# A change to a kernel

A Trainium2 kernel in Tile. Each change is traced through the code before it is run; then its result is given, and at the end why.

## The inputs

From the reference program:

~~~python
kernel_name = 'mk_adj_preln_d4_adj_256_5be0ea'
~~~

The reference program's inputs, by name, type and shape:

~~~text
x: float32 [4096, 256]
adj: int32 [4096, 4096]
L0_gnn_W: float32 [256, 256]
L0_gnn_a: float32 [4, 128]
L1_gnn_W: float32 [256, 256]
L1_gnn_a: float32 [512, 1]
L2_gnn_weights: float32 [4, 256, 64]
L2_gnn_biases: float32 [4, 64]
L2_gnn_phis: float32 [4, 128, 1]
L3_gnn_Wq: float32 [256, 256]
L3_gnn_bq: float32 [256]
L3_gnn_Wk: float32 [256, 256]
L3_gnn_bk: float32 [256]
L3_gnn_Wv: float32 [256, 256]
L3_gnn_bv: float32 [256]
~~~

## The kernel

This version passes the check below. Parts that the changes do not touch are left out, as marked.

~~~python
from contextlib import ExitStack
import concourse.bass as bass
import concourse.tile as tile
from concourse import mybir
from concourse.bass import ts
from concourse.masks import make_identity
from concourse._compat import with_exitstack
F32 = mybir.dt.float32
F16 = mybir.dt.float16
BF16 = mybir.dt.bfloat16
I32 = mybir.dt.int32
AF = mybir.ActivationFunctionType
ALU = mybir.AluOpType
AX = mybir.AxisListType
PSUM = bass.MemoryType.PSUM
DRAM = bass.MemoryType.DRAM
P = 128
D = 256
KC = D // P
IB = 512
SUB = IB // P
JG = 4
EPS = 1e-5
NEG = -(2.0**100)
TO_L3 = 1e4 * 2.0**-100
LAG = 3
U32 = mybir.dt.uint32
F8 = mybir.dt.float8e4
CH = 256
TOPK = 24
CAPS = [
# ... lines 32 to 34 left out
MARK = 8192.0
FAR = -1e30
W = 264
WL = W + TOPK
ORDER = [b for k in range(16) for b in (k, 31 - k)]
FIRST = [31, 30, 29, 28, 0] + [b for k in range(1, 14) for b in (28 - k, k)] + [14]
RING = 36 * 512
AT_ONCE = 8
EARLY = 6
OWN = 2 * D + 12
ROW = OWN + TOPK + 4
RAW = 8
AHEAD = 4
BOUND = 4900.0
class Sparse:
    def __init__(self, ctx, tc, x, adj, out):
        self.ctx, self.tc, self.nc = ctx, tc, tc.nc
        self.x_in, self.adj, self.out = x, adj, out
        self.n = x.shape[0]
        self.nt = self.n // P
    def run(self, w0, a0, w1, a1, w2, b2, phi2, wq, bq, wk, bk, wv, bv):
        tc, nc = self.tc, self.nc
        with ExitStack() as ctx:
            const = self.const = ctx.enter_context(tc.tile_pool(name="s_const", bufs=1))
            self.dram = ctx.enter_context(tc.tile_pool(name="s_dram", bufs=1, space=DRAM))
            self.work = ctx.enter_context(tc.tile_pool(name="s_work", bufs=1))
            nc.scalar.preload_act_table_set("natural_log_exp_and_others")
            E = mybir.EngineType
            with tc.manual_schedule(engines={E.PE, E.DVE, E.Activation, E.SP}):
                self.given = (w1, a1, w2, b2, phi2, wq, bq, wk, bk, wv, bv)
                self.lists(w0, a0)
            return self.layers()
    def constants(self):
        nc, const = self.nc, self.const
        self.ident = const.tile([P, P], F32, name="s_ident")
        make_identity(nc, self.ident)
        self.ident_bf = const.tile([P, P], BF16, name="s_ident_bf")
        nc.vector.tensor_copy(self.ident_bf, self.ident)
        self.mark = const.tile([P, P], BF16, name="s_mark")
        nc.vector.tensor_scalar(self.mark, self.ident, MARK, None, ALU.mult)
        self.below = const.tile([P, P], BF16, name="s_below")
        ones = self.ones = const.tile([P, P], BF16, name="s_ones")
        nc.vector.memset(ones, 1.0)
        nc.vector.memset(self.below, -1.0)
        nc.gpsimd.affine_select(
            out=self.below, in_=self.below, pattern=[[-1, P]], compare_op=ALU.is_ge, fill=0.0,
            base=0, channel_multiplier=1,
        )
        self.eps = const.tile([P, 1], F32, name="s_eps")
        nc.vector.memset(self.eps, EPS)
    def load_w(self, name, w):
        w_sb = self.const.tile([P, KC, D], F32, name=f"s_w_{name}")
        if len(w.shape) == 3:
            for c in range(KC):
                self.nc.sync.dma_start(
                    out=w_sb[:, c, :].rearrange("p (h f) -> p h f", h=4),
                    in_=w[:, ts(c, P), :].rearrange("h p f -> p h f"),
                )
        else:
            self.nc.sync.dma_start(out=w_sb, in_=w.rearrange("(c p) f -> p c f", p=P))
        return w_sb
    def extended(self, name, w, a, H, bias=None):
        nc, const = self.nc, self.const
        per = D // H
        we = const.tile([P, KC, W], F32, name=f"s_we_{name}")
        nc.gpsimd.memset(we[:, :, D:W], 0.0)
        if len(w.shape) == 3:
            for c in range(KC):
# ... lines 103 to 108 left out
        ab = self.work.tile([P, 2, H, per], F32, name=f"s_a_{name}", tag="ab", bufs=2)
# ... lines 110 to 113 left out
        be = None
        rows = [(we[:, c, :]) for c in range(KC)]
        if bias is not None:
            be = const.tile([P, W], F32, name=f"s_be_{name}")
# ... lines 118 to 122 left out
        for i, r in enumerate(rows):
            if i and H == 4:
                yield
            for k, at in ((1, D), (0, D + H)):
                pr = self.work.tile([P, H, per], F32, name=f"s_wa_{name}_{i}_{k}", tag="wa")
# ... lines 128 to 132 left out
    def weights(self):
        nc, const = self.nc, self.const
        w1, a1, w2, b2, phi2, wq, bq, wk, bk, wv, bv = self.given
        second = self.extended("l1", w1, a1, 1)
        next(second)
        yield
        third = self.extended("l2", w2, phi2, 4, bias=b2)
        next(third)
        self.we1, _ = next(second)
        yield
        for made in third:
            yield
        self.we2, self.be2 = made
        self.wq = self.load_w("q", wq)
        self.wkv = const.tile([P, KC, 2 * D], F32, name="s_wkv")
        nc.sync.dma_start(out=self.wkv[:, :, 0:D], in_=wk.rearrange("(c p) f -> p c f", p=P))
        nc.sync.dma_start(out=self.wkv[:, :, D:], in_=wv.rearrange("(c p) f -> p c f", p=P))
        self.bqkv = const.tile([P, 3 * D], F32, name="s_bqkv")
        for k, v in enumerate((bq, bk, bv)):
            nc.sync.dma_start(
                out=self.bqkv[:, ts(k, D)],
                in_=v.rearrange("(o d) -> o d", o=1).partition_broadcast(P),
            )
        yield
    def tables(self):
        nc = self.nc
        self.tab = []
        for l in range(3):
            t = self.dram.tile([self.n + 1, WL if l == 1 else W], F32, name=f"s_tab{l}")
            self.tab.append(t)
        self.tab.append(self.dram.tile([self.n + 1, 2 * D], F32, name="s_tab3"))
        self.placed = self.dram.tile([self.n, ROW], F32, name="s_placed")
        raw = lambda name: self.pool.tile([P, self.n // 4], F32, name=name, tag="raw", bufs=RAW)
        none = raw("s_none")[0:1, : 2 * D]
# ... lines 167 to 175 left out
    def lists(self, w0, a0):
        tc, nc, nt, n = self.tc, self.nc, self.nt, self.n
        self.ok = self.const.tile([P, 8], F32, name="s_ok")
        nc.vector.memset(self.ok, 1.0)
        with ExitStack() as ctx:
            self.pool = ctx.enter_context(tc.tile_pool(name="s_scan", bufs=2))
            self.pacc = ctx.enter_context(tc.tile_pool(name="s_macc", bufs=4, space=PSUM))
            self.pp = ctx.enter_context(tc.tile_pool(name="s_mp", bufs=3, space=PSUM))
            self.pe = ctx.enter_context(tc.tile_pool(name="s_me", bufs=1, space=PSUM))
            self.top = self.pool.tile([P, nt, TOPK], F32, name="s_top", bufs=1)
            self.sums = self.pool.tile([P, nt, 4], F32, name="s_sums", bufs=1)
            self.keep = self.pool.tile([P, nt, ROW], F32, name="s_keep", bufs=1)
            self.ids = self.keep[:, :, OWN:].bitcast(U32)
            self.scan(w0, a0)
    def scan(self, w0, a0):
        nc, nt, n = self.nc, self.nt, self.n
        halves, groups = 2 * nt, nt // 4
        raw, low = {}, {}
        state = {"load": 0, "cast": 0}
        def load(upto):
            while state["load"] < min(upto, 4 * nt):
                q = state["load"]
                raw[q] = self.pool.tile([P, n // 4], I32, name=f"s_raw_{q}", tag="raw", bufs=RAW)
                nc.sync.dma_start(
                    out=raw[q], in_=self.adj[ts(q // 4, P), ts(q % 4, n // 4)]
                )
                state["load"] += 1
        def cast(upto):
            while state["cast"] < min(upto, 4 * nt):
                q = state["cast"]
                r, h = divmod(q, 4)
                if h == 0:
                    low[r] = self.pool.tile([P, n], F8, name=f"s_low_{r}", tag="low", bufs=5)
                nc.scalar.activation(
                    low[r][:, ts(h, n // 4)], raw.pop(q), AF.Copy, saturate=False,
                    accum_out=self.sums[:, r, h : h + 1],
                )
                state["cast"] += 1
        self.ident = self.const.tile([P, P], F32, name="s_ident")
        make_identity(nc, self.ident)
        self.eps = self.const.tile([P, 1], F32, name="s_eps")
        nc.vector.memset(self.eps, EPS)
        xl = lambda g: self.keep[:, 4 * g : 4 * (g + 1), 0:D]
        bring = lambda g: nc.sync.dma_start(
            out=xl(g),
            in_=self.x_in[4 * g * P : 4 * (g + 1) * P, :].rearrange("(t p) d -> p t d", p=P),
        )
        norms, scale = {}, {}
        def stats(g, k):
            if k == 0:
                norms[g] = self.norms_of(self.pool, xl(g), 4, f"t{g}")
            next(norms[g])
        def scaled(g):
            scale[g] = next(norms[g])
        bring(0)
        first = self.extended("l0", w0, a0, 4)
        next(first)
        self.tables()
        load(4)
# ... lines 235 to 237 left out
        for k in range(4):
            stats(0, k)
        next(norms[0])
        scaled(0)
        *_, (self.we0, _) = first
        cast(2)
        self.constants()
        for g in range(1, 3):
            for k in range(4):
                stats(g, k)
            next(norms[g])
            scaled(g)
            cast(2 * g + 2)
        later = self.weights()
        next(later)
        todo = {e: {} for e in ("act", "pe", "dve", "pool")}
        def plan(engine, at, *work):
            todo[engine].setdefault(at, []).extend(work)
        def run(engine, at):
            for work in todo[engine].pop(at, ()):
                work()
        def table(u):
            rn = scale[u // 2]
            h = self.pool.tile([P, 2, D], F32, name=f"s_h_t{u}", tag="h", bufs=2)
            for k in range(2):
                i = 2 * (u % 2) + k
                nc.scalar.activation(
                    h[:, k, :], self.keep[:, 2 * u + k, 0:D], AF.Relu,
                    bias=rn[:, 4 + i : 5 + i], scale=rn[:, i : i + 1],
                )
            yield
            pt = self.pp.tile([P, IB], F32, tag="ps", name=f"s_pt_t{u}")
# ... lines 270 to 273 left out
            ht = self.pool.tile([P, 2, KC, P], F32, name=f"s_ht_t{u}", tag="ht", bufs=2)
# ... lines 275 to 280 left out
            yield
        for u in range(2 * groups):
            stages = table(u)
            step = lambda stages=stages: next(stages)
            for engine, after in (("act", 0), ("pe", 1), ("act", 2), ("pe", 4), ("act", 5)):
                plan(engine, 2 * u + after, step)
        for g in range(3, groups):
            begin = 4 * (g - 3)
            for k in range(4):
                plan("dve", begin + k, lambda g=g, k=k: stats(g, k))
            plan("act", begin + 6, lambda g=g: next(norms[g]))
            plan("dve", begin + 8, lambda g=g: scaled(g))
        for r in range(nt):
            plan("pool", 8 * (r + 1), lambda r=r: self.number(r))
        whole, last = [], 0
        for j in range(nt // 2):
            begin = max(4 * (10 + j), 4 * (4 * j + 4))
            stages = self.early(j)
            step = lambda stages=stages: next(stages)
            plan("pool", begin, step)
            last = max(last + 13 if j else begin + 24, begin + 17)
            plan("dve", last, step)
            for k in range(3):
                plan("dve", last + 2 + k, step)
            for k in range(EARLY + 1):
                plan("pe", last + 6 + 2 * k, step)
            plan("act", last + 2 * EARLY + 8, step)
            whole.append(last + 2 * EARLY + 8)
        counted = 4 * (halves - 7)
        sorting = self.sort()
        plan("pe", counted, lambda: next(sorting))
        plan("dve", counted + 1, lambda: next(sorting))
        placed = 0
        end = max(whole)
        for at in range(end + 1):
            t, s = divmod(at, 4)
            r, half = divmod(t, 2)
            if s == 0:
                g = t - 3
                if 0 <= g < groups:
# ... lines 321 to 325 left out
                    )
                if t + 3 < groups:
                    bring(t + 3)
                if 2 <= t < 7:
                    next(later, None)
            if s in (0, 2):
                load(state["cast"] + RAW)
                cast(2 * t + 4 + min(10, max(0, t - 8)) + s // 2 + 1)
            run("act", at)
            run("pe", at)
            if t < halves:
                if s == 0 and half == 0:
                    cand = self.pool.tile(
                        [P, n // CH, 8], F32, name=f"s_cand_{r}", tag="cand", bufs=2
                    )
                self.marks(r, 4 * half + s, low[r], cand)
                if s == 3 and half == 1:
                    self.merge(r, cand)
            run("dve", at)
            run("pool", at)
            if t > halves - 6 and t not in (halves - 4, halves):
                upto = min(placed + (2 if s % 2 else 1), 12 if t < halves else nt)
                while placed < upto and whole[placed // 2] < at:
                    self.to_place(placed)
                    placed += 1
# ... lines 351 to 354 left out
    def constants(self):
        nc, const, pool = self.nc, self.const, self.pool
        nt, n = self.nt, self.n
        self.ident_bf = const.tile([P, P], BF16, name="s_ident_bf")
        nc.vector.tensor_copy(self.ident_bf, self.ident)
        self.mark = const.tile([P, P], BF16, name="s_mark")
        nc.vector.tensor_scalar(self.mark, self.ident, MARK, None, ALU.mult)
        G = n // IB
        of = [self.ident[:, k : k + 1] for k in range(3)]
        either = pool.tile([P, 2], F32, name="s_either", bufs=1)
        nc.vector.tensor_tensor(either[:, 0:1], of[0], of[1], ALU.add)
        nc.vector.tensor_scalar(either[:, 1:2], of[1], float(CH), None, ALU.mult)
        place = pool.tile([P, 2, CH], F32, name="s_place", bufs=1)
        nc.gpsimd.iota(
            place, pattern=[[0, 2], [-1, CH]], base=CH, channel_multiplier=0,
            allow_small_or_imprecise_dtypes=True,
        )
        places = self.places = const.tile([P, IB], BF16, name="s_places")
        halves = places.rearrange("p (k c) -> p k c", k=2)
        nc.vector.tensor_scalar(place, place, of[0], of[2], ALU.mult, ALU.add)
        nc.vector.tensor_scalar(halves[:, 0, :], place[:, 0, :], either[:, 1:2], None, ALU.add)
        nc.vector.tensor_copy(halves[:, 1, :], place[:, 1, :])
        tall = pool.tile([P, G], F32, name="s_tall", bufs=1)
        nc.gpsimd.iota(
            tall, pattern=[[-IB, G]], base=n - IB, channel_multiplier=0,
            allow_small_or_imprecise_dtypes=True,
        )
        short = pool.tile([P, G], F32, name="s_short", bufs=1)
        nc.vector.tensor_scalar(short, tall, of[2], either[:, 0:1], ALU.mult, ALU.add)
        stands = self.stands = const.tile([P, G, P], BF16, name="s_stands")
        nc.vector.tensor_copy(stands, short.unsqueeze(2).to_broadcast([P, G, P]))
        nc.gpsimd.memset(self.ids, n)
        own = pool.tile([P, nt], F32, name="s_own", bufs=1)
        nc.gpsimd.iota(
            own, pattern=[[P, nt]], base=0, channel_multiplier=1,
            allow_small_or_imprecise_dtypes=True,
        )
        nc.gpsimd.tensor_copy(self.ids[:, :, TOPK], own)
        self.below = const.tile([P, P], BF16, name="s_below")
        ones = self.ones = const.tile([P, P], BF16, name="s_ones")
        nc.gpsimd.memset(ones, 1.0)
        nc.gpsimd.memset(self.below, -1.0)
        nc.gpsimd.affine_select(
            out=self.below, in_=self.below, pattern=[[-1, P]], compare_op=ALU.is_ge, fill=0.0,
            base=0, channel_multiplier=1,
        )
    def marks(self, r, g, lo, cand):
        nc = self.nc
        pt = self.pacc.tile([P, IB], F32, tag="acc", name=f"s_pt_{r}_{g}")
        nc.tensor.matmul(pt, lhsT=self.mark, rhs=lo[:, ts(g, IB)], start=True, stop=False)
        if g == r // SUB:
            nc.tensor.matmul(
                pt[:, ts(r % SUB, P)], lhsT=self.ident_bf, rhs=self.mark, start=False, stop=False
            )
        nc.tensor.matmul(pt, lhsT=self.stands[:, g, :], rhs=self.places, start=False, stop=True)
        for k in range(IB // CH):
            nc.vector.max(out=cand[:, g * (IB // CH) + k, :], in_=pt[:, ts(k, CH)])
    def merge(self, r, cand):
        nc = self.nc
        v = cand.rearrange("p c e -> p (c e)")
        for k in range(TOPK // 8):
            m = self.top[:, r, ts(k, 8)]
            nc.vector.max(out=m, in_=v)
            if k + 1 < TOPK // 8:
                nc.vector.match_replace(out=v, in_to_replace=m, in_values=v, imm_value=0.0)
    def number(self, r):
        nc, n = self.nc, self.n
        ids = self.pool.tile([P, TOPK - 1], F32, name=f"s_ids_{r}", tag="ids")
        self.in_turn(
            nc.gpsimd.tensor_scalar(ids, self.top[:, r, 1:], MARK, MARK + n, ALU.max, ALU.min)
        )
        self.in_turn(
            nc.gpsimd.tensor_scalar(
                self.ids[:, r, 0 : TOPK - 1], ids, -1.0, MARK + n, ALU.mult, ALU.add
            )
        )
    def early(self, j):
        nc, pool = self.nc, self.pool
        E, H = EARLY, 4
        two = self.keep[:, 2 * j : 2 * j + 2, :]
        g = pool.tile([P, 2, E, W], F32, name=f"s_g_{j}", tag="g", bufs=3)
        for u in range(2):
            for k in range(E):
                self.fetched = self.in_turn(
                    self.fetch(g[:, u, k, :], self.tab[0], self.ids[:, 2 * j + u, k : k + 1])
                )
        yield
        most, src, tot = (two[:, :, 2 * D + k * H : 2 * D + (k + 1) * H] for k in range(3))
        e = pool.tile([P, 2, E + 1, H], F32, name=f"s_ee_{j}", tag="ee", bufs=2)
        nc.vector.tensor_tensor(e[:, :, E, :], most, src, ALU.add)
        nc.vector.tensor_tensor(
            e[:, :, :E, :], g[:, :, :, D : D + H],
            src.unsqueeze(2).to_broadcast([P, 2, E, H]), ALU.add,
        )
        nc.vector.scalar_tensor_tensor(e, e, 0.2, e, ALU.mult, ALU.max)
        by_head = e.rearrange("p u k h -> p u h k")
        nc.vector.tensor_reduce(most, by_head, AX.X, ALU.max)
        nc.vector.tensor_tensor(
            by_head, by_head, most.unsqueeze(3).to_broadcast([P, 2, H, E + 1]), ALU.subtract
        )
        p = self.pe.tile([P, 2, E + 1, H], F32, name=f"s_pe_{j}", tag="p", bufs=1)
        nc.scalar.activation(p, e, AF.Exp)
        yield
        nc.vector.tensor_reduce(tot, p.rearrange("p u k h -> p u h k"), AX.X, ALU.add)
        me = pool.tile([P, 2, D], F32, name=f"s_mee_{j}", tag="mee", bufs=2)
        nc.vector.tensor_tensor(
            me.rearrange("p u (h d) -> p u h d", h=H),
            two[:, :, D : 2 * D].rearrange("p u (h d) -> p u h d", h=H),
            p[:, :, E, :].unsqueeze(3).to_broadcast([P, 2, H, D // H]), ALU.mult,
        )
        for u in range(2):
            yield
            v = g[:, u, :, 0:D].rearrange("p k (h d) -> p k h d", h=H)
            nc.vector.tensor_tensor(
                v, v, p[:, u, 0:E, :].unsqueeze(3).to_broadcast([P, E, H, D // H]), ALU.mult
            )
        yield
        acc = self.pp.tile([P, IB], F32, name=f"s_ae_{j}", tag="ps")
        acc = acc.rearrange("p (u d) -> p u d", u=2)
        nc.tensor.matmul(acc, lhsT=self.ident, rhs=me, start=True, stop=False)
        yield
        for k in range(E):
            nc.tensor.matmul(
                acc, lhsT=self.ident, rhs=g[:, :, k, 0:D], start=False, stop=(k == E - 1)
            )
            yield
        nc.scalar.copy(two[:, :, D : 2 * D], acc)
        yield
    def norms_of(self, pool, x, m, name):
        nc = self.nc
        mv = pool.tile([P, m, 2], F32, name=f"s_mv_{name}", tag="mv", bufs=2)
        for k in range(m):
            st = pool.tile([P, 6], F32, name=f"s_st_{name}_{k}", tag="st", bufs=3)
            nc.vector.bn_stats(st, x[:, k, :] if m > 1 else x)
            nc.vector.bn_aggr(mv[:, k, :], st)
            if m > 1:
                yield None
        y = pool.tile([P, 3, m], F32, name=f"s_y_{name}", tag="y", bufs=2)
        nc.scalar.activation(y[:, 0, :], mv[:, :, 1], AF.Ln, bias=self.eps)
        nc.vector.tensor_scalar(y[:, 2, :], mv[:, :, 1], EPS, -0.5, ALU.add, ALU.mult)
        nc.scalar.activation(y[:, 1, :], y[:, 0, :], AF.Exp, scale=-0.5)
        yield None
        nc.vector.tensor_tensor(y[:, 0, :], y[:, 1, :], y[:, 1, :], ALU.mult)
        nc.vector.tensor_tensor(y[:, 0, :], y[:, 0, :], y[:, 2, :], ALU.mult)
        rn = pool.tile([P, 2 * m], F32, name=f"s_rn_{name}", tag="rn", bufs=2)
        nc.vector.scalar_tensor_tensor(
            rn[:, 0:m], y[:, 0, :], 1.5, y[:, 1, :], ALU.add, ALU.mult
        )
        nc.vector.scalar_tensor_tensor(
            rn[:, m:], mv[:, :, 0], -1.0, rn[:, 0:m], ALU.mult, ALU.mult
        )
        yield rn
    def sort(self):
        nc, nt = self.nc, self.nt
        lst = self.pool
        wide = lambda name: lst.tile([P, self.n // 4], F32, name=name, tag="raw", bufs=RAW)
        edges = self.edges = lst.tile([P, nt], F32, name="s_edges", bufs=1)
        nc.vector.tensor_reduce(edges, self.sums, AX.X, ALU.add)
        deg = lst.tile([P, nt], F32, name="s_deg", bufs=1)
        nc.vector.tensor_scalar(deg, edges, -1.0, float(TOPK), ALU.add, ALU.min)
        nc.vector.tensor_scalar(deg, deg, 0.0, None, ALU.max)
        Q = TOPK + 1
        num = lst.tile([P, Q], F32, name="s_num", bufs=1)
# ... lines 518 to 523 left out
        hot = lst.tile([P, Q, nt], BF16, name="s_hot", bufs=1)
# ... lines 525 to 530 left out
        total = [self.pp.tile([P, IB], F32, tag="ps", name=f"s_total{a}") for a, _ in parts]
        rank = [self.pacc.tile([P, IB], F32, tag="acc", name=f"s_rank{a}") for a, _ in parts]
# ... lines 533 to 549 left out
        posf = lst.tile([P, nt], F32, name="s_posf", bufs=1)
        nc.vector.tensor_reduce(posf, place.rearrange("p (q t) -> p t q", q=Q), AX.X, ALU.add)
        self.pos = lst.tile([P, nt], U32, name="s_pos", bufs=1)
# ... lines 553 to 555 left out
    def to_place(self, t):
        nc, tc = self.nc, self.tc
        i = nc.gpsimd.indirect_dma_start(
            out=self.placed[:, :],
            out_offset=bass.IndirectOffsetOnAxis(ap=self.pos[:, t : t + 1], axis=0),
            in_=self.keep[:, t, :], in_offset=None,
        )
        tc.add_manual_dep(
            i.ins, self.fetched.ins.name,
            mybir.DependencyInfo(mybir.DependencyClass.NoSync, mybir.DependencyReason.SCHED_ONLY),
            reason="turn",
        )
        tc.declare_no_dep(i.ins, group="placed", reason="places differ")
        tc.add_to_no_dep_group("placed", i.ins)
        self.sent.append(i.ins)
    def checks(self):
        nc, nt, ok, top, lst = self.nc, self.nt, self.ok, self.top, self.pool
        lim = lst.tile([P, TOPK], F32, name="s_lim", bufs=1)
# ... lines 574 to 577 left out
        over = lst.tile([P, TOPK], F32, name="s_over", bufs=1)
        nc.vector.tensor_tensor(over, self.ran[:, 0:TOPK, nt - 1], lim, ALU.is_le)
        nc.vector.tensor_reduce(ok[:, 3:4], over, AX.X, ALU.min)
        some = lst.tile([P, self.n // 4], F32, name="s_some", tag="raw", bufs=RAW)
        some = some[:, : nt * TOPK].rearrange("p (t k) -> p t k", t=nt)
        nc.vector.tensor_scalar(some, top, MARK, None, ALU.is_gt)
        have = lst.tile([P, nt], F32, name="s_have", bufs=1)
# ... lines 585 to 591 left out
    def reload(self):
        nc, tc, nt, n = self.nc, self.tc, self.nt, self.n
        by_place = self.placed.rearrange("(b p) k -> p b k", p=P)
        near = self.near = self.big.tile([P, nt, 32], U32, name="s_near")
        for a, b in ((0, 2), (nt - 2, nt), (2, nt - 2)):
# ... lines 597 to 600 left out
            if a == 0:
                for i in self.sent:
                    tc.add_manual_dep(
# ... lines 604 to 611 left out
        self.own_f = self.big.tile([P, nt], F32, name="s_own_f")
        nc.vector.tensor_copy(self.own_f, near[:, :, TOPK])
        where = self.big.tile([P, nt], F32, name="s_place_of")
# ... lines 615 to 619 left out
        self.away = self.big.tile([P, nt, TOPK], F32, name="s_away")
# ... lines 621 to 623 left out
    def normed(self, pool, xt, name, into=None):
        stages = self.norms_of(pool, xt, 1, name)
        next(stages)
        yield None
        rn = next(stages)
        h = into
        if h is None:
            h = pool.tile([P, D], F32, name=f"s_h_{name}", tag="h", bufs=2)
        self.nc.scalar.activation(h, xt, AF.Relu, bias=rn[:, 1:2], scale=rn[:, 0:1])
        yield h
    def turned(self, pool, h, name):
        nc = self.nc
        ht = pool.tile([P, KC, P], F32, name=f"s_ht_{name}", tag="ht", bufs=3)
        pt = self.pp.tile([P, IB], F32, tag="ps", name=f"s_pht_{name}")
        for c in range(KC):
            nc.tensor.transpose(pt[:, ts(c, P)], h[:, ts(c, P)], self.ident)
        yield None
        nc.scalar.copy(ht, pt[:, : KC * P].rearrange("p (c r) -> p c r", c=KC))
        yield ht
    def times(self, ht, w, width, name):
        ps = self.pp.tile([P, IB], F32, tag="ps", name=f"s_ps_{name}")
        for c in range(KC):
            self.nc.tensor.matmul(
                ps[:, :width], lhsT=ht[:, c, :], rhs=w[:, c, :],
                start=(c == 0), stop=(c == KC - 1),
            )
        return ps[:, :width]
    def fetch(self, out, table, idx):
        return self.nc.gpsimd.indirect_dma_start(
            out=out, out_offset=None, in_=table[:, :],
            in_offset=bass.IndirectOffsetOnAxis(ap=idx, axis=0),
        )
    def in_turn(self, i):
        self.tc.keep_in_program_order(i)
        return i
    def send(self, table, idx, in_):
        self.nc.gpsimd.indirect_dma_start(
            out=table[:, :], out_offset=bass.IndirectOffsetOnAxis(ap=idx, axis=0),
            in_=in_, in_offset=None,
        )
    def own(self, b):
        return self.near[:, b, TOPK : TOPK + 1]
    def layers(self):
        tc, nc, nt = self.tc, self.nc, self.nt
        with ExitStack() as ctx:
            big = self.big = ctx.enter_context(tc.tile_pool(name="s_big", bufs=1))
            self.pool = ctx.enter_context(tc.tile_pool(name="s_main", bufs=2))
            self.pacc = ctx.enter_context(tc.tile_pool(name="s_pacc", bufs=4, space=PSUM))
            shares = ctx.enter_context(tc.tile_pool(name="s_pe", bufs=1, space=PSUM))
            self.pp = ctx.enter_context(tc.tile_pool(name="s_pp", bufs=3, space=PSUM))
            self.turns = 0
            self.shares = shares.tile([P, IB], F32, name="s_shares")
            rx = big.tile([P, nt, D + WL], F32, name="s_rx")
# ... lines 677 to 681 left out
            self.ring = big.tile([P, RING], F32, name="s_ring")
            self.eself = big.tile([P, nt, 4], F32, name="s_eself")
            self.norms = big.tile([P, 2, nt], F32, name="s_norms")
            self.both = big.tile([P, nt], F32, name="s_both")
# ... lines 686 to 690 left out
    def slots(self, l, b):
        return max(CAPS[b] - EARLY, 0) if l == 0 else CAPS[b]
    def layer(self, l):
        nc, nt, vs = self.nc, self.nt, {}
        wide = (W, WL, W, 2 * D)[l]
        slots = RING // wide
        ring = self.ring[:, : slots * wide].rearrange("p (k w) -> p k w", w=wide)
        order = ORDER if l else FIRST
        todo, held, at = list(order), {}, 0
        made = []
        def fill(i):
            nonlocal at
            while todo and nt - len(todo) <= i + AHEAD:
                j = todo[0]
                K = self.slots(l, j)
# ... lines 706 to 712 left out
                if l == 3:
                    vs[j] = self.pool.tile([P, D], F32, name=f"s_vself_{j}", tag="vself", bufs=5)
# ... lines 715 to 722 left out
        def settle(c, parts=(0, 1)):
            if 0 in parts and c in sums:
                behind[c] = self.settle(l, c, sums.pop(c), made)
                next(behind[c])
            if 1 in parts and c in behind:
                next(behind[c])
        def norm(d):
            if l < 3 and d in behind:
                turning[d] = self.turned(self.pool, next(behind.pop(d)), f"{l + 1}_{d}")
                next(turning[d])
        def product(d):
            if d in turning:
                rows[d] = self.advance(l + 1, d, next(turning.pop(d)), made)
                next(rows[d])
        def third(d):
            if d in rows:
                next(rows.pop(d), None)
            for send in made:
                self.send(*send)
            made.clear()
        S, N = (0, 1) if l == 1 else (2, 3)
# ... lines 744 to 773 left out
    def scores(self, l, b, mine, g):
        nc, pool = self.nc, self.pool
        H = 1 if l == 1 else 4
        K = self.slots(l, b)
        if K == 0:
            return None
        e = pool.tile([P, TOPK, H], F32, name=f"s_e_{l}_{b}", tag="e", bufs=3)
# ... lines 781 to 814 left out
        top = pool.tile([P, H], F32, name=f"s_m_{l}_{b}", tag="m", bufs=3)
# ... lines 816 to 819 left out
        if l == 1:
            p = pool.tile([P, TOPK, H], F32, name=f"s_p_{l}_{b}", tag="p", bufs=2)
# ... lines 822 to 825 left out
    def mutual(self, b, g):
        nc, pool = self.nc, self.pool
        K = CAPS[b]
        eq = pool.tile([P, CAPS[0], TOPK - 1], BF16, name=f"s_eq_{b}", tag="eq", bufs=1)
# ... lines 830 to 832 left out
        has = pool.tile([P, CAPS[0]], F32, name=f"s_has_{b}", tag="has", bufs=1)
# ... lines 834 to 838 left out
    def weigh(self, l, b, me, g, p):
        nc, pool = self.nc, self.pool
        H = 1 if l == 1 else 4
        K = self.slots(l, b)
        tot = pool.tile([P, H], F32, name=f"s_t_{l}_{b}", tag="t", bufs=3)
        if K == 0:
            nc.vector.reciprocal(tot, self.before[b])
            mev = pool.tile([P, D], F32, name=f"s_me_{l}_{b}", tag="me", bufs=4)
# ... lines 847 to 851 left out
        else:
            by_head = p[:, : K + 1, :].rearrange("p k h -> p h k")
            if l == 0:
                was = pool.tile([P, H], F32, name=f"s_was_{b}", tag="was", bufs=2)
# ... lines 856 to 865 left out
        both = self.pacc.tile([P, 2, D], F32, tag="acc", name=f"s_acc_{l}_{b}")
# ... lines 867 to 880 left out
        else:
            mev = pool.tile([P, D], F32, name=f"s_me_{l}_{b}", tag="me", bufs=4)
# ... lines 883 to 913 left out
    def settle(self, l, b, acc, made):
        nc, pool = self.nc, self.pool
        xt = self.x[b]
        if l == 0:
            ex = pool.tile([P, D], F32, name=f"s_ex_{b}", tag="ex", bufs=2)
# ... lines 919 to 921 left out
        if l == 3:
            y = pool.tile([P, D], F32, name=f"s_out_{b}", tag="out", bufs=3)
# ... lines 924 to 936 left out
    def advance(self, l, b, ht, made):
# ... lines 938 to 953 left out
        else:
# ... lines 955 to 957 left out
            kv = pool.tile([P, 2 * D], F32, name=f"s_kv_{b}", tag="kv", bufs=3)
# ... lines 959 to 963 left out
            qk = pool.tile([P, 4, 64], F32, name=f"s_qk_{b}", tag="qk", bufs=2)
# ... lines 965 to 969 left out
            for k, v in ((0, q), (1, kv[:, 0:D])):
                junk = pool.tile([P, D], F32, name=f"s_sq_{b}_{k}", tag="sq", bufs=1)
# ... lines 972 to 974 left out
    def verdict(self):
# ... lines 976 to 978 left out
        nm = pool.tile([P, 2], F32, name="s_nm")
        nc.vector.tensor_reduce(nm, self.norms, AX.X, ALU.max)
        low = pool.tile([P, 1], F32, name="s_okmin")
        nc.vector.tensor_reduce(low, ok, AX.X, ALU.min)
        tr = self.pp.tile([P, IB], F32, tag="ps", name="s_tr")
        for k, v in enumerate((nm[:, 0:1], nm[:, 1:2], low)):
            nc.tensor.transpose(tr[0:1, ts(k, P)], v, self.ident)
        r = pool.tile([1, 4], F32, name="s_r")
# ... lines 987 to 993 left out
        bad = pool.tile([1, 1], I32, name="s_bad")
        nc.vector.tensor_scalar(bad, r[:, 0:1], -1.0, 1.0, ALU.mult, ALU.add)
        return nc.values_load(bad[0:1, 0:1], min_val=0, max_val=1)
class Net:
    def __init__(self, ctx, tc, x, adj, out):
# ... lines 999 to 1001 left out
        self.nt = self.n // P
        self.nb = self.n // IB
        const = ctx.enter_context(tc.tile_pool(name="const", bufs=1))
        self.const = const
        self.big = ctx.enter_context(tc.tile_pool(name="big", bufs=1))
        self.dram = ctx.enter_context(tc.tile_pool(name="dram", bufs=1, space=DRAM))
        self.pacc = ctx.enter_context(tc.tile_pool(name="pacc", bufs=4, space=PSUM))
        self.pp = ctx.enter_context(tc.tile_pool(name="pp", bufs=4, space=PSUM))
        self.ident = const.tile([P, P], F32, name="ident")
        make_identity(nc, self.ident)
        self.ident_bf = const.tile([P, P], BF16, name="ident_bf")
        nc.vector.tensor_copy(self.ident_bf, self.ident)
        self.ident_h = const.tile([P, P], F16, name="ident_h")
        nc.vector.tensor_copy(self.ident_h, self.ident)
        self.off_diag = const.tile([P, P], BF16, name="off_diag")
        nc.vector.tensor_scalar(self.off_diag, self.ident, -1.0, 1.0, ALU.mult, ALU.add)
        self.sel = const.tile([8, 8, P], F32, name="sel")
# ... lines 1019 to 1021 left out
        self.x = self.big.tile([P, self.nt, D], F32, name="x_sb")
# ... lines 1023 to 1027 left out
        self.mask = self.dram.tile([self.n, self.n], BF16, name="mask_d")
        self.mask_t = self.dram.tile([self.n, self.n], BF16, name="mask_t_d")
        self.load_masks(adj)
    def psum(self, name):
        return self.pp.tile([P, IB], F32, tag="ps", name=name)
    def load_masks(self, adj):
        nc, tc = self.nc, self.tc
        per = 8
        with tc.tile_pool(name="mload", bufs=2) as pool:
            for b in range(self.nb):
                cols = pool.tile([P, self.nt, IB], BF16, name=f"mcols_{b}", tag="mcols")
                for s in range(SUB):
                    it = b * SUB + s
                    raw = pool.tile([P, self.n], I32, name=f"adj_{it}", tag="adj")
                    nc.sync.dma_start(out=raw, in_=adj[ts(it, P), :])
                    row = pool.tile([P, self.n], BF16, name=f"mrow_{it}", tag="mrow")
                    nc.vector.tensor_scalar(row, raw, 0.0, NEG, ALU.is_equal, ALU.mult)
                    nc.sync.dma_start(out=self.mask[ts(it, P), :], in_=row)
                    for j0 in range(0, self.nt, per):
                        k = min(per, self.nt - j0)
                        pt = self.pp.tile([P, per, P], BF16, tag="ps", name=f"mt_{it}_{j0}")
# ... lines 1049 to 1057 left out
    def norm_stats(self, pool, name):
        nc, nt = self.nc, self.nt
        mv = pool.tile([P, nt, 2], F32, name=f"mv_{name}")
        for t in range(nt):
            st = pool.tile([P, 6], F32, name=f"st_{name}_{t}", tag="st", bufs=4)
            nc.vector.bn_stats(st, self.x[:, t, :])
            nc.vector.bn_aggr(mv[:, t, :], st)
        std = pool.tile([P, nt], F32, name=f"std_{name}")
        nc.vector.tensor_scalar(std, mv[:, :, 1], EPS, None, ALU.add)
        nc.scalar.activation(std, std, AF.Sqrt)
        rstd = pool.tile([P, nt], F32, name=f"rstd_{name}")
        nc.vector.reciprocal(rstd, std)
        nmr = pool.tile([P, nt], F32, name=f"nmr_{name}")
        nc.vector.scalar_tensor_tensor(nmr, mv[:, :, 0], -1.0, rstd, ALU.mult, ALU.mult)
        return rstd, nmr
    def h_chunk(self, pool, rstd, nmr, g, name, into=None):
        nc = self.nc
        hs = []
        for s in range(SUB):
            t = g * SUB + s
            if into is None:
                h = pool.tile([P, D], F32, name=f"h_{name}_{t}", tag="h", bufs=2 * SUB)
# ... lines 1080 to 1085 left out
        ht = pool.tile([P, KC, IB], F32, name=f"ht_{name}_{g}", tag="ht", bufs=2)
# ... lines 1087 to 1092 left out
    def times(self, ht, w, s, name):
        ps = self.psum(name)
        for c in range(KC):
            self.nc.tensor.matmul(
                ps[:, :D], lhsT=ht[:, c, ts(s, P)], rhs=w[:, c, :],
                start=(c == 0), stop=(c == KC - 1),
            )
        return ps[:, :D]
    def rows(self, pool, cols, b, k, name):
        nc = self.nc
        pt = self.psum(f"prow_{name}_{b}")
        for s in range(SUB):
            nc.tensor.transpose(pt[:k, ts(s, P)], cols[:, b * SUB + s, :], self.ident)
        r = pool.tile([8, IB], F32, name=f"row_{name}_{b}", tag="rows", bufs=2)
        nc.vector.tensor_copy(r[:k, :], pt[:k, :])
        return r
    def spread(self, dst, r, k, c, name):
        ps = self.psum(name)
        self.nc.tensor.matmul(ps, lhsT=self.sel[:k, c, :], rhs=r[:k, :], start=True, stop=True)
        self.nc.scalar.copy(dst, ps)
    def finish(self, pool, acc, b, name, elu=False, store=False):
        nc = self.nc
        tr = []
        for h in range(4):
            a = pool.tile([65, IB], F32, name=f"fa_{name}_{b}_{h}", tag="fa", bufs=4)
            nc.scalar.copy(a, acc[h][:65, :])
            tr.append(a)
        for s in range(SUB):
# ... lines 1121 to 1125 left out
            rec = pool.tile([P, 4], F32, name=f"rec_{name}_{t}", tag="rec", bufs=2)
            nc.vector.reciprocal(rec, pv[:, :, 64])
            o = pool.tile([P, 4, 64], F32, name=f"o_{name}_{t}", tag="o", bufs=2)
# ... lines 1129 to 1133 left out
            if elu:
                e = pool.tile([P, D], F32, name=f"e_{name}_{t}", tag="e", bufs=2)
# ... lines 1136 to 1146 left out
    def graph_attention(self, name, w, a, heads, slope, bias=None, elu=False, loops=False):
        nc, tc, nt, n = self.nc, self.tc, self.nt, self.n
        H = heads
        per = D // H
        with ExitStack() as ctx:
            keep = ctx.enter_context(tc.tile_pool(name=f"keep_{name}", bufs=1))
            vals = self.big.tile([P, nt, 260], F32, tag="vals", name=f"vals_{name}")
            src = keep.tile([P, nt, H], F32, name=f"src_{name}")
            dst = keep.tile([P, nt, H], F32, name=f"dst_{name}")
            top = keep.tile([P, nt, H], F32, name=f"top_{name}")
# ... lines 1157 to 1161 left out
            with tc.tile_pool(name=f"max_{name}", bufs=1) as mp:
                drow = mp.tile([P, H, n], F32, name=f"drow_{name}")
                with tc.tile_pool(name=f"prep_{name}", bufs=1) as pool:
                    w_sb = pool.tile([P, KC, D], F32, name=f"w_{name}")
# ... lines 1166 to 1173 left out
                    a_sb = pool.tile([P, 2, H, per], F32, name=f"a_{name}")
# ... lines 1175 to 1178 left out
                    if bias is not None:
                        b_sb = pool.tile([P, 4, 64], F32, name=f"b_{name}")
                        nc.sync.dma_start(out=b_sb, in_=bias.partition_broadcast(P))
                    rstd, nmr = self.norm_stats(pool, name)
                    for g in range(self.nb):
# ... lines 1184 to 1186 left out
                        for s in range(SUB):
# ... lines 1188 to 1196 left out
                            else:
                                wt = pool.tile([P, D], F32, name=f"wt_{name}_{t}", tag="wt", bufs=3)
# ... lines 1199 to 1203 left out
                            for k, to in ((0, src), (1, dst)):
                                pr = pool.tile(
# ... lines 1206 to 1212 left out
                for t in range(nt):
                    m = mp.tile([P, n], BF16, name=f"m_{name}_{t}", tag="m", bufs=2)
# ... lines 1215 to 1219 left out
                    for h in range(H):
                        junk = mp.tile([P, n], BF16, name=f"junk_{name}_{t}_{h}", tag="junk")
# ... lines 1222 to 1225 left out
            z = keep.tile([P, nt, H], F32, name=f"z_{name}")
            nc.vector.tensor_tensor(z, src, top, ALU.add)
            nc.vector.scalar_tensor_tensor(z, z, slope, z, ALU.mult, ALU.max)
            ab = keep.tile([P, nt, 2 * H], F32, name=f"ab_{name}")
# ... lines 1230 to 1233 left out
            dst_hi = keep.tile([P, nt, H], F32, name=f"dst_hi_{name}")
            nc.vector.tensor_scalar(dst_hi, dst, 1.0 - slope, None, ALU.mult)
            dst_lo = keep.tile([P, nt, H], F32, name=f"dst_lo_{name}")
            nc.vector.tensor_scalar(dst_lo, dst, slope, None, ALU.mult)
            pool = ctx.enter_context(tc.tile_pool(name=f"main_{name}", bufs=1))
            for b in range(self.nb):
                r = self.rows(pool, ab, b, 2 * H, f"ab{name}")
                abb = []
                for h in range(H):
                    u = pool.tile([P, 2, IB], F32, name=f"abb_{name}_{b}_{h}", tag="abb", bufs=2 * H)
# ... lines 1244 to 1246 left out
                acc = [
                    self.pacc.tile([P, IB], F32, tag="acc", name=f"acc_{name}_{b}_{k}")
                    for k in range(4)
                ]
                for j0 in range(0, nt, JG):
                    m = pool.tile([P, JG, IB], BF16, name=f"mt_{name}_{b}_{j0}", tag="mt", bufs=3)
# ... lines 1253 to 1258 left out
                    for j in range(j0, j0 + JG):
# ... lines 1260 to 1263 left out
                        e = pool.tile([P, H, IB], F32, name=f"e_{name}_{b}_{j}", tag="sc", bufs=3)
# ... lines 1265 to 1272 left out
                        for h in range(H):
                            p = pool.tile([P, IB], F32, name=f"p_{name}_{b}_{j}_{h}", tag="p", bufs=4)
# ... lines 1275 to 1289 left out
                else:
                    for s in range(SUB):
                        t = b * SUB + s
                        rec = pool.tile([P, 1], F32, name=f"rec_{name}_{t}", tag="rec", bufs=2)
# ... lines 1294 to 1298 left out
    def dot_attention(self, wq, bq, wk, bk, wv, bv):
        nc, tc, nt, n, nb = self.nc, self.tc, self.nt, self.n, self.nb
        scale = 1.0 / 8.0
        with ExitStack() as ctx:
            keep = ctx.enter_context(tc.tile_pool(name="keep_l3", bufs=1))
            vals = self.big.tile([P, nt, 260], F32, tag="vals", name="vals_l3")
            v4 = vals.rearrange("p t (h d) -> p t h d", h=4)
            nc.gpsimd.memset(v4[:, :, :, 64:65], 1.0)
            qt = keep.tile([P, KC, n], F32, name="qt")
            kt = keep.tile([P, KC, n], F32, name="kt")
            neg_max = keep.tile([P, nt, 4], F32, name="neg_max")
            with tc.tile_pool(name="prep_l3", bufs=1) as pool:
                ws = []
                for k, w in (("q", wq), ("k", wk), ("v", wv)):
                    w_sb = pool.tile([P, KC, D], F32, name=f"w{k}_sb")
                    nc.sync.dma_start(out=w_sb, in_=w.rearrange("(c p) f -> p c f", p=P))
                    ws.append(w_sb)
                qk_bias = pool.tile([P, 2, KC], F32, name="qk_bias")
# ... lines 1317 to 1319 left out
                bv_sb = pool.tile([P, 4, 64], F32, name="bv_sb")
# ... lines 1321 to 1344 left out
            alone = [keep.tile([P, 4, IB], F32, name=f"alone_{k}") for k in range(2)]
# ... lines 1346 to 1349 left out
            def heads_of(b):
                u = alone[b % 2]
                for h in range(4):
                    r = (h % 2) * 64
                    nc.scalar.copy(u[r : r + 64, h, :], qt[r : r + 64, h // 2, ts(b, IB)])
                return u
            with tc.tile_pool(name="max_l3", bufs=2) as pool:
                tops = pool.tile([P, nt * 4, nb], F32, name="tops", bufs=1)
                for t in range(nt):
                    raw = pool.tile([P, n], BF16, name=f"m_l3_{t}", tag="m")
                    nc.sync.dma_start(out=raw, in_=self.mask_t[ts(t, P), :])
                    m = pool.tile([P, n], F16, name=f"mh_l3_{t}", tag="mh")
# ... lines 1362 to 1364 left out
                    for h in range(4):
                        for g in range(nb):
# ... lines 1367 to 1371 left out
                            junk = pool.tile([P, IB], F16, name=f"junk_l3_{t}_{h}_{g}", tag="junk")
# ... lines 1373 to 1380 left out
            pool = ctx.enter_context(tc.tile_pool(name="main_l3", bufs=1))
            for b in range(nb):
                q = heads_of(b)
                r = self.rows(pool, neg_max, b, 4, "nm")
                nmb = pool.tile([P, 4, IB], F32, name=f"nmb_{b}", tag="nmb")
                for h in range(4):
                    self.spread(nmb[:, h, :], r, 4, h, f"pnm_{b}_{h}")
                acc = [
                    self.pacc.tile([P, IB], F32, tag="acc", name=f"acc_l3_{b}_{k}")
# ... lines 1390 to 1392 left out
                def weigh():
                    j, h, p = waiting.pop(0)
                    nc.tensor.matmul(
                        acc[h][:65, :], lhsT=v4[:, j, h, :], rhs=p,
                        start=(j == 0), stop=(j == nt - 1),
                    )
                for j0 in range(0, nt, JG):
                    raw = pool.tile([P, JG, IB], BF16, name=f"mt_l3_{b}_{j0}", tag="mt", bufs=2)
# ... lines 1401 to 1406 left out
                    m = pool.tile([P, JG, IB], F16, name=f"mth_l3_{b}_{j0}", tag="mth", bufs=2)
                    nc.vector.tensor_scalar(m, raw, TO_L3, None, ALU.mult)
                    for j in range(j0, j0 + JG):
                        for h in range(4):
# ... lines 1411 to 1418 left out
                            e = pool.tile([P, IB], F32, name=f"e_l3_{b}_{j}_{h}", tag="sc", bufs=3)
                            nc.vector.tensor_tensor(e, ps, nmb[:, h, :], ALU.add)
                            p = pool.tile([P, IB], F32, name=f"p_l3_{b}_{j}_{h}", tag="p", bufs=LAG + 2)
# ... lines 1422 to 1445 left out
_INS = [
# ... lines 1447 to 1450 left out
def kernel(**inputs):
# ... lines 1452 to 1458 left out
    for name in _INS:
        a = _np.ascontiguousarray(inputs[name])
        arrays[f"in_{name}_dram"] = a
        args.append(
            nc.dram_tensor(
# ... lines 1464 to 1466 left out
    args.append(
        nc.dram_tensor(
# ... lines 1469 to 1476 left out
~~~

## The check

Each version is built for the chip and then run in the instruction-level simulator with its race detector on. The run must end, and the outputs must be finite and agree with the reference within bounds. A version can fail by a data race, a semaphore race, a deadlock, NaN or inf, wrong values, a read of memory that it has not written, or a refusal by the build. The simulator fills memory that was never written with NaN and refuses most reads of bytes that still belong to an earlier tile. Tile gives a tile its slot at its first write; tiles of one tag take their slots in the order in which the code first writes them, while other ready work may be reordered; a deadlock over slots is found when the kernel is built. The race detector takes semaphore waits and drains, with what follows from them, as order. Queue order serves between TensorE's matmuls and transposes, except in the row-tile case below; on another engine it does not order a compute instruction's write after an earlier compute instruction's read, whatever the distance. It also counts as data races, when nothing orders them, two engines on one PSUM bank and 32-partition quadrant, reads included; two matmuls from different row tiles of one tiling mode into one bank and quadrant; and two Pool instructions in which different Q7 cores both read or both write the same 16 partitions, the cores being counted from each operand's start partition. A wait on an engine's compute instruction covers its earlier compute instructions. Most reads of SBUF or PSUM bytes last written under another tensor's name are refused, padding included.

## Change 1, to the kernel above

~~~diff
--- before.py
+++ after.py
@@ -82,6 +82,10 @@
         )
         self.eps = const.tile([P, 1], F32, name="s_eps")
         nc.vector.memset(self.eps, EPS)
+        self.over = self.const.tile([P, 1], F32, name="s_over_mark")
+        nc.vector.memset(self.over, -MARK)
+        self.none = self.const.tile([P, 1], F32, name="s_none_n")
+        nc.vector.memset(self.none, float(n))
     def load_w(self, name, w):
         w_sb = self.const.tile([P, KC, D], F32, name=f"s_w_{name}")
         if len(w.shape) == 3:
@@ -215,6 +219,10 @@
         make_identity(nc, self.ident)
         self.eps = self.const.tile([P, 1], F32, name="s_eps")
         nc.vector.memset(self.eps, EPS)
+        self.over = self.const.tile([P, 1], F32, name="s_over_mark")
+        nc.vector.memset(self.over, -MARK)
+        self.none = self.const.tile([P, 1], F32, name="s_none_n")
+        nc.vector.memset(self.none, float(n))
         xl = lambda g: self.keep[:, 4 * g : 4 * (g + 1), 0:D]
         bring = lambda g: nc.sync.dma_start(
             out=xl(g),
@@ -235,19 +243,13 @@
         bring(1)
         load(RAW - 2)
         bring(2)
+        self.constants()
         for k in range(4):
             stats(0, k)
         next(norms[0])
         scaled(0)
+        cast(2)
         *_, (self.we0, _) = first
-        cast(2)
-        self.constants()
-        for g in range(1, 3):
-            for k in range(4):
-                stats(g, k)
-            next(norms[g])
-            scaled(g)
-            cast(2 * g + 2)
         later = self.weights()
         next(later)
         todo = {e: {} for e in ("act", "pe", "dve", "pool")}
@@ -284,17 +286,18 @@
             step = lambda stages=stages: next(stages)
             for engine, after in (("act", 0), ("pe", 1), ("act", 2), ("pe", 4), ("act", 5)):
                 plan(engine, 2 * u + after, step)
-        for g in range(3, groups):
-            begin = 4 * (g - 3)
+        for g in range(1, groups):
+            begin = 0 if g == 1 else 2 if g == 2 else 4 * (g - 3) + 2
+            slow = g > 2
             for k in range(4):
-                plan("dve", begin + k, lambda g=g, k=k: stats(g, k))
-            plan("act", begin + 6, lambda g=g: next(norms[g]))
-            plan("dve", begin + 8, lambda g=g: scaled(g))
+                plan("dve", begin + k * (g > 1), lambda g=g, k=k: stats(g, k))
+            plan("act", begin + (6 if slow else 4 if g == 2 else 1), lambda g=g: next(norms[g]))
+            plan("dve", begin + (8 if slow else 5 if g == 2 else 2), lambda g=g: scaled(g))
         for r in range(nt):
-            plan("pool", 8 * (r + 1), lambda r=r: self.number(r))
+            plan("act", 8 * (r + 1) + 2, lambda r=r: self.number(r))
         whole, last = [], 0
         for j in range(nt // 2):
-            begin = max(4 * (10 + j), 4 * (4 * j + 4))
+            begin = max(4 * (10 + j), 16 * (j + 1) + 3)
             stages = self.early(j)
             step = lambda stages=stages: next(stages)
             plan("pool", begin, step)
@@ -343,7 +346,7 @@
                     self.merge(r, cand)
             run("dve", at)
             run("pool", at)
-            if t > halves - 6 and t not in (halves - 4, halves):
+            if t > halves - 6 and not nt // 2 * 16 <= at < nt // 2 * 16 + 4:
                 upto = min(placed + (2 if s % 2 else 1), 12 if t < halves else nt)
                 while placed < upto and whole[placed // 2] < at:
                     self.to_place(placed)
@@ -419,14 +422,10 @@
                 nc.vector.match_replace(out=v, in_to_replace=m, in_values=v, imm_value=0.0)
     def number(self, r):
         nc, n = self.nc, self.n
-        ids = self.pool.tile([P, TOPK - 1], F32, name=f"s_ids_{r}", tag="ids")
-        self.in_turn(
-            nc.gpsimd.tensor_scalar(ids, self.top[:, r, 1:], MARK, MARK + n, ALU.max, ALU.min)
-        )
-        self.in_turn(
-            nc.gpsimd.tensor_scalar(
-                self.ids[:, r, 0 : TOPK - 1], ids, -1.0, MARK + n, ALU.mult, ALU.add
-            )
+        a = self.pool.tile([P, TOPK - 1], F32, name=f"s_ids_{r}", tag="ids")
+        nc.scalar.activation(a, self.top[:, r, 1:], AF.Relu, bias=self.over)
+        nc.scalar.activation(
+            self.ids[:, r, 0 : TOPK - 1], a, AF.Relu, bias=self.none, scale=-1.0
         )
     def early(self, j):
         nc, pool = self.nc, self.pool
@@ -482,7 +481,7 @@
         yield
     def norms_of(self, pool, x, m, name):
         nc = self.nc
-        mv = pool.tile([P, m, 2], F32, name=f"s_mv_{name}", tag="mv", bufs=2)
+        mv = pool.tile([P, m, 2], F32, name=f"s_mv_{name}", tag="mv", bufs=3)
         for k in range(m):
             st = pool.tile([P, 6], F32, name=f"s_st_{name}_{k}", tag="st", bufs=3)
             nc.vector.bn_stats(st, x[:, k, :] if m > 1 else x)
~~~

### Trace

1. The diff, hunk by hunk.
 - First `constants`: adds `self.over` and `self.none` memsets, using `n`.
 - `scan` setup: two [P, 1] F32 tiles, `s_over_mark` (-MARK) and `s_none_n` (n), in the const pool.
 - `scan` prologue: `self.constants()` moves ahead of `stats(0, k)`, `cast(2)` moves ahead of exhausting `first`, and the loop over groups 1 and 2 with its `cast(4)` and `cast(6)` goes.
 - Plans: groups 1 and 2 enter the timed plan, groups from 3 start two ticks later, and `number` moves from "pool" to "act" at 8(r+1)+2.
 - `early` begins at max(40+4j, 16(j+1)+3).
 - Placement pauses at ticks 256..259 only, not at t=60.
 - `number`: two ScalarE Relu activations replace two GpSimd tensor_scalars; tag `ids` stays.
 - `mv` goes from 2 to 3 buffers.

2. Is `n` undefined in the first `constants`? That body sets only `nc, const = self.nc, self.const`, so a call would raise NameError. But class `Sparse` defines `constants` a second time, after `scan`, and the later definition replaces it. The first body never runs. The live tiles are those in `scan`, where `nc, nt, n = ...` binds `n`. Their names differ from `s_over` and `s_none`; the printed `none` and `over` elsewhere are locals.

3. `constants()` earlier: it reads `self.ident` (made above by `make_identity`), `self.keep` through `self.ids`, and `self.pool`. All are bound before the call. The memset of `self.ids` covers columns OWN onward (524..551), while `bring` fills columns 0..255, so they share no bytes.

4. Casting with n=4096, nt=32. The state on entering the loop is 2 instead of 6. At t=0, s=0, `load(10)` runs and then `cast(2*t+4+0+0+1)` = `cast(5)`. Raw tiles 0..5 plus `s_none` and `s_far` hold all eight slots; q=6 and q=7 take the slots of `s_none` and `s_far`, and q=8 and 9 those of q=0 and 1, already cast. At s=2, `load(13)` and `cast(6)` follow. `marks(0, 0..3)` at t=0 needs columns 0..2047, which are q=0 and 1: present. A middle row r at t=2r has 4r+5 or more casts and needs 4r+2. At the end, t=57 gives an upper bound of 129 ≥ 128 before `sort` at tick 228, so `sums` is complete.

5. Do norm results arrive before `table(u)` reads `scale[u // 2]`? The first read for group g is at act tick 4g.
 - g=1: all four stats at dve 0, Ln/Exp at act 1, scaled at dve 2, read at 4.
 - g=2: stats 2..5, act 6, dve 7, read at 8.
 - g=3: begin 2, stats 2..5, act 8, dve 10, read at 12.
 - g=7: begin 18, act 24, dve 26, read at 28.

 Each generator gets four stat steps, one norm step and one scaled step, as its yields require. Input order also holds: `bring(3)` at tick 0 precedes stats at 2, and `bring(4)` at 4 precedes 6.

6. Slots under the manual order. The `mv` tiles live over: g1 0–2, g2 2–7, g3 2–10, g4 6–14, g5 10–18. At tick 2 the dve list runs `scaled(1)` first, then the first stats of g2 and g3. At tick 6, g2, g3 and g4 are live, which is three of three. At tick 10, g2 is already free; `scaled(3)` was planned before the g5 stats too. `rn` keeps two buffers: rn2 is written at 7 and rn0 was last read at act 2; in general rn g at 4g-2 replaces rn g-2, last read at 4g-6. `y` lives 1–2, 6–7, 8–10, 12–14, never more than two. No cycle arises from these tags.

7. `number` on ScalarE. `merge(r)` finishes at tick 8r+7; the activations come at 8r+10. The values: a = max(top - 8192, 0), then max(4096 - a, 0). The old form gave 4096 - min(max(top - 8192, 0), 4096), which is the same. All are integers below 2^24, so fp32 and the U32 write keep them exact. For an empty place top is below MARK, a=0 and the id is n, as before. The Trainium skill's ScalarE activation page gives `func(scale * in + bias)`, allows a per-partition pointer bias, and has relu in every table set. Both bias tiles are memset on VectorE before, and Tile orders those reads. The skill does not say anything against a 32-bit integer SBUF output there; fp32 values are converted on write.

8. Who else touches those id bytes? The GpSimd memset precedes, and the indirect fetch and the scatter in `to_place` read. Rows 2j+1 are numbered at 16j+18 and fetched from 16j+19 or later: j=0 at 40, j=2 at 51 (number(5) at 50), j=15 at 259 (number(31) at 258). The fetch is traced after its producer, so Tile puts a wait there. Losing `in_turn` on `number` removes no data wait, because dependencies come from the accesses.

9. Pipeline of `early`. `last` runs 64, 77, 90, ..., 181, then 196, 212, ..., 276, and `end` is 296. `g` has three buffers: fetch 3 at 67 comes before the last matmul on g0 at 82, so GpSimd must hold. Does anything up to 82 need later GpSimd work? DVE needs fetch 1 (at 77) and fetch 0, both earlier; `number` now sits on ScalarE. It waits for the old memset and for `merge`, not for the held fetch, whose id rows are others. That leaves no cycle. PSUM `p` is free at last+4, and the next comes no sooner than last+13.

10. `ps` has three buffers around `sort` at 228/229. The accumulator with last=212 lives 218–232; that with last=228 starts at 234. `total` has one entry per part, and `parts` is left out, so its full count stays unread; the printed accumulators hold one slot at 228, as with the old last=209 (215–229).

11. Placement at t=60: `whole[placed // 2] < at` holds, since rows 0..11 end by 149. `self.pos` comes from `sort`, begun at 228; parts of it are left out. Fetch 14 is at 243 and fetch 15 at 259, inside the pause. Each send names the latest `self.fetched`, an earlier instruction. Rows 30 and 31 have whole=296, not below the last tick, so the left-out tail handles them, as it would when whole equalled `end` before.

12. Space: growth is one 32-byte `mv` buffer and two [P, 1] tiles, about 96 bytes per partition. The total cannot be formed with `extended`, `sort` and others left out.

13. Weighing: no fault followed. The riskiest access is the fetch's read of ids now written on ScalarE; `max(4 * (10 + j), 16 * (j + 1) + 3)` after `8 * (r + 1) + 2` closes it. What remains is left-out code and the unsummed space. The forecast is a pass.

Verdict before the run: it passes the check (chance of passing: 83 in 100).

### Result

The version passed the check. It also gave the right result on a Trainium2 chip.

## Why change 1 passed

A near version deadlocked:

~~~text
DeadlockException: Deadlock detected!
Tile s_mv_t4_364 (needed by I-367, InstBNStatsAggregate from kernel.py::488) is waiting for a slot of tag 'mv' of pool 's_scan' (bufs=2); all of that tag's slots are held by s_mv_t2_273, s_mv_t3_277.
Tile s_raw_17_513 (needed by I-514, InstDMACopy from kernel.py::203) is waiting for a slot of tag 'raw' of pool 's_scan' (bufs=8); all of that tag's slots are held by s_raw_10_251, s_raw_11_253, s_raw_12_255, s_raw_13_298, s_raw_14_341, s_raw_15_415, s_raw_16_459, s_raw_9_208.
If the tiles on a line above must be live at the same time, raise bufs= for their tag or give some of them another tag.
  line 1471, in kernel: with _tile.TileContext(nc) as tc:
~~~

From that version to this one:

~~~diff
--- before.py
+++ after.py
@@ -482,5 +482,5 @@
     def norms_of(self, pool, x, m, name):
         nc = self.nc
-        mv = pool.tile([P, m, 2], F32, name=f"s_mv_{name}", tag="mv", bufs=2)
+        mv = pool.tile([P, m, 2], F32, name=f"s_mv_{name}", tag="mv", bufs=3)
         for k in range(m):
             st = pool.tile([P, 6], F32, name=f"s_st_{name}_{k}", tag="st", bufs=3)
~~~

The tightest place is tag `mv` of pool `s_scan`. `scaled(g)` makes the last read of a group's `mv` tile, through `mv[:, :, 0]`.

The changed plan puts the first stats of g2 and g3 at dve tick 2 and of g4 at tick 6. `scaled(2)` comes at tick 7 and `scaled(3)` at tick 10. At tick 6 three `mv` tiles are therefore live, and `bufs=3` in `norms_of` holds them all. At tick 10 `scaled(3)` was planned ahead of g5's stats, so the count stays within three.

The near version differs only in `bufs=2`. Its message shows `s_mv_t4_364`, needed by I-367, waiting while `s_mv_t2_273` and `s_mv_t3_277` hold both slots. I-367 is a VectorE instruction, and the read that would free t2 comes later in VectorE's manually scheduled order, so the engine waits on itself. The `raw` line is likely a follow-on.

The kernel before the change was safe with two: g1 and g2 finished ahead of the loop, and g3, g4 and g5 began at 0, 4 and 8, with `scaled(3)` planned first at 8.

The rule comes from the code and the message: where the waiting first write stands ahead of the freeing last read on one manually ordered engine, a tag needs as many slots as tiles live between first write and last read in program order. Tag `g` has four such tiles at tick 67 and only three slots, yet it passes: its waiting write is on GpSimd, and by step 9 nothing up to the freeing matmul at 82 needs later GpSimd work.

The trace in hindsight. The forecast was right. Step 6 decided it: it listed the `mv` lifetimes, found g2, g3 and g4 live at tick 6, "three of three", and the near version's message names the same three tiles.



Step 7's "fp32 values are converted on write" for the U32 output was assumed rather than cited; the pass and the chip run settle it. Step 11's tail for rows 30 and 31, step 10's number of `total` tiles and step 12's unsummed space rested on left-out lines. The build and the correct result settle all three for this version.

To carry over. When per-group work is moved into a manually ordered engine plan, list each tag's tiles from first write to last read tick by tick, and compare the largest number live with `bufs`, minding the order within one tick.
